# A change to a kernel

A Trainium2 kernel in raw Bass. Each change is traced through the code before it is run; then its result is given, and at the end why.

## The inputs

From the reference program:

~~~python
kernel_name = 'mk_sandwich_d1_jaxref_r4_9dda8c'
~~~

The reference program's inputs, by name, type and shape:

~~~text
L0_attn_x: float32 [1, 4096, 256]
L0_attn_ln1_g: float32 [256]
L0_attn_ln1_b: float32 [256]
L0_attn_ln2_g: float32 [256]
L0_attn_ln2_b: float32 [256]
L0_attn_att_mix_k: float32 [1, 1, 256]
L0_attn_att_mix_v: float32 [1, 1, 256]
L0_attn_att_mix_r: float32 [1, 1, 256]
L0_attn_time_decay: float32 [256]
L0_attn_time_first: float32 [256]
L0_attn_Wk: float32 [256, 256]
L0_attn_Wv: float32 [256, 256]
L0_attn_Wr: float32 [256, 256]
L0_attn_Wo: float32 [256, 256]
L0_attn_ffn_mix_k: float32 [1, 1, 256]
L0_attn_ffn_mix_r: float32 [1, 1, 256]
L0_attn_Wk_ffn: float32 [1024, 256]
L0_attn_Wr_ffn: float32 [256, 256]
L0_attn_Wv_ffn: float32 [256, 1024]
L0_ffn_w1s: float32 [256, 1024]
L0_ffn_w2s: float32 [256, 1024]
L0_ffn_w3s: float32 [1024, 256]
L0_ffn_W1: float32 [8, 256, 1024]
L0_ffn_W2: float32 [8, 256, 1024]
L0_ffn_W3: float32 [8, 1024, 256]
L0_ffn_Wg: float32 [256, 8]
~~~

## The kernel

This version passes the check below. Parts that the changes do not touch are left out, as marked.

~~~python
from contextlib import ExitStack
import concourse.bass as bass
from concourse import mybir
F32 = mybir.dt.float32
F16 = mybir.dt.float16
I32 = mybir.dt.int32
U32 = mybir.dt.uint32
ALU = mybir.AluOpType
ACT = mybir.ActivationFunctionType
AX = mybir.AxisListType
P = 128
T = 4096
C = 256
CT = C // P
F = 1024
FT = F // P
E = 8
CH = 256
TT = CH // P
NC = T // CH
NS = (T + E * (P - 1)) // P
# ... lines 22 to 29 left out
PIECE = CT * F
BIG = -1e38
GUS = 2
PAIRS = FT // 2
def wait(eng, sem, value):
    if not isinstance(value, int) or value > 0:
        eng.wait_ge(sem, value)
def build(nc, a):
    ctx = ExitStack()
    with ctx:
# ... lines 40 to 44 left out
        def S(name):
            if name not in sems:
                sems[name] = ctx.enter_context(nc.semaphore(name))
            return sems[name]
# ... lines 49 to 59 left out
        expert_w = [arena[:, b * 6 * PIECE:(b + 1) * 6 * PIECE].rearrange("p (m h n) -> p m h n", m=3, h=2)
                    for b in range(2)]
        ident = sb("ident", [P])
# ... lines 63 to 102 left out
        kf_s = sb("kf_s", [2, FT, CH], F16)
        kf = kf_s.rearrange("p h f n -> p (h f n)").bitcast(F32).rearrange("p (f n) -> p f n", f=FT)
        sh_s = sb("sh_s", [2, FT, CH], F16)
# ... lines 106 to 130 left out
        slot_f = sb("slot_f", [3, NS])
# ... lines 132 to 134 left out
        slot_row = sb("slot_row", [NS], I32)
        slot_x = [normed[0][:, 0, :], normed2[:, 0, :]]
        slot_rest = [rows[b][:, 1, 0:OFF + 1] for b in range(2)]
        slot_xs = [mix_s[b][:, :, :, 0:P] for b in range(2)]
        slot_g = [ex[:, b].rearrange("p k n -> p (k n)") for b in range(2)]
        slot_h = [kf_s[:, :, :, b * P:(b + 1) * P] for b in range(2)]
        slot_sum = [normed[1][:, b, :] for b in range(2)]
        slot_out = [normed[0][:, 1, :], normed2[:, 1, :]]
        slot_id = [row_of[b][:, 0:1] for b in range(2)]
        tp = [ps(f"tp{b}", [CT, CH]) for b in range(2)]
        up = [ps(f"up{b}", [2, CH]) for b in range(4)]
        yp = [ps(f"yp{b}", tok) for b in range(2)]
        x_tok = a["x"].rearrange("o (c t p) d -> (o c) p t d", c=NC, p=P)
# ... lines 148 to 152 left out
        pieces = [(tiles(a[n]), CT, C, flat(small[w]))
                  for n, w in (("kT", "k"), ("vT", "v"), ("rT", "r"), ("frT", "fr"))]
        pieces.append((tiles(a["gate"]), CT, E, flat(w_gate)))
        pieces.append((tiles(a["fkT"]), CT, F, flat(w_fk)))
        for m, n in enumerate(("w1s", "w2s", "w3s")):
# ... lines 158 to 165 stand in the diff
        def own_pieces(when, i, part=0):
            return range(*when.get((i, part), (0, 0))) if isinstance(i, int) else ()
        def early_piece(i, p, h):
            return [(h - 1, 0 if p == 0 else 2)] if not isinstance(i, int) or 0 <= h - 1 < E else []
        def late_piece(i, p, h):
# ... lines 171 to 173 left out
        def on(c):
            return not isinstance(c, int) or 0 <= c < NC
        def at_step(i, n):
            return isinstance(i, int) and i == n
        def chunk_steps(eng, step):
            turns = (NC - 4) // 2 - 1
            for i in range(-1, 4):
                step(i, i % 2, i // 2)
            with eng.Fori(0, turns) as turn:
                step(2 * turn + 4, 0, turn + 2)
# ... lines 184 to 192 stand in the diff
                step(2 * turn + 5, 1, turn + 2)
            for j in range(4 + 2 * turns, NS + 2):
                step(j, j % 2, j // 2)
        def is_slot(j):
            return not isinstance(j, int) or 0 <= j < NS
# ... lines 198 to 200 left out
        def _(sp):
            def load_own(n):
                src, k, width, _ = pieces[n]
# ... lines 204 to 208 left out
            def load_expert(e, m):
# ... lines 210 to 213 left out
                sp.dma_start(raw[m].rearrange("p (k n) -> p k n", k=(CT, CT, FT)[m]),
# ... lines 215 to 238 left out
            def step(i, p, h):
# ... lines 240 to 251 left out
                if at_step(i, NC - 1):
                    zeros_behind_tokens()
                if at_step(i, NC + 1):
                    zeros_at_ends()
            chunk_steps(sp, step)
            sp.wait_ge(S("zeroed"), 16 * E)
            sp.wait_ge(S("zeroed_rest"), 16 * E)
        def three(pe, out, stat, mov, first, last):
            pe.matmul(out, stat(0), mov(0), start=first, stop=False)
            pe.matmul(out, stat(0), mov(1), start=False, stop=False)
            return pe.matmul(out, stat(1), mov(0), start=False, stop=last)
        @block.tensor
        def _(pe):
            def transposes(bank, src, done):
                for t in range(TT):
                    for k in range(CT):
                        m = pe.transpose(bank[:, k, t * P:(t + 1) * P], src[:, t, k * P:(k + 1) * P], ident[:])
                m.then_inc(S(done), 1)
            def channel_major(bank, weights, x, done):
                for j in range(2):
                    for k in range(CT):
                        m = three(pe, bank[:, j, :], lambda s: weights(j, s, k), lambda s: x[:, s, k, :],
                                  k == 0, k == CT - 1)
                m.then_inc(S(done), 1)
            def token_major(bank, x, w, tiles, done, ready=None):
                for t in range(TT):
                    for k in range(tiles):
                        if ready and t == 0 and k % 2 == 0:
                            ready(k // 2)
# ... lines 281 to 286 stand in the diff
                def projection(m):
                    if not on(c0):
                        return
                    name = ("k", "v", "r")[m]
                    w = small[name]
                    if at_step(i, 0) and m == 0:
                        pe.wait_ge(S("piece_lo"), NEEDS_KVR)
                    wait(pe, S("mix_lo"), 3 * c0 + m + 1)
                    if on(c2 - 1):
                        wait(pe, S(("gu", "gelu", "gu")[m]), PAIRS * c2 - (1, 0, 0)[m])
# ... lines 297 to 300 left out
                    channel_major(up[m], lambda j, s, k: w[:, s, k, j * P:(j + 1) * P], mix_s[m], name + "_mm")
                def transpose_normed2():
                    if on(c1):
                        wait(pe, S("normed2"), TT * (c1 + 1))
                        wait(pe, S("xnT"), CT * (c0 + 1) if on(c0) else CT * NC)
                        transposes(tp[1], normed2, "t2_mm")
                def transpose_xf():
                    if on(c2):
                        wait(pe, S("xf"), TT * (c2 + 1))
                        wait(pe, S("placed"), c2)
                        transposes(tp[0], rows[p][:, :, XF:XF + C], "t4_mm")
                def transpose_next():
                    if on(i + 1):
                        wait(pe, S("normed"), TT * (i + 2))
                        wait(pe, S("xn2T"), CT * c0)
                        transposes(tp[1], normed[1 - p], "t0_mm")
                def gate():
                    if not on(c2):
                        return
                    if at_step(i, 2):
                        pe.wait_ge(S("piece_lo"), NEEDS_SHARED)
                    wait(pe, S("xf_lo"), c2 + 1)
                    for t in range(TT):
                        for k in range(CT):
                            m = three(pe, tp[0][:, 0, t * E:(t + 1) * E],
                                      lambda s: xf_s[:, s, k, t * P:(t + 1) * P],
                                      lambda s: w_gate[:, s, k, :], k == 0, k == CT - 1)
                    m.then_inc(S("gate_mm"), 1)
                def ranks():
                    if not on(c2):
                        return
                    if at_step(i, 2):
                        pe.wait_ge(S("triangle"), 3)
                    wait(pe, S("onehot"), TT * (c2 + 1))
                    rank = tp[0][:, 1, 0:TT * E].rearrange("p (t e) -> p t e", t=TT)
                    total = tp[0][:, 1, TT * E:2 * TT * E].rearrange("p (t e) -> p t e", t=TT)
# ... lines 337 to 344 left out
                def shared_of(g, mat, bank, done):
                    channel_major(bank, lambda j, s, k: shared_w[:, mat, s, k * F + (2 * g + j) * P:
                                                                 k * F + (2 * g + j + 1) * P], xf_s, done)
                def shared_gate(g):
# ... lines 349 to 353 left out
                    if g >= 2:
                        if on(c1):
                            wait(pe, S("relu"), 4 * c1 + 2 * g - 3)
                        else:
                            wait(pe, S("gelu"), PAIRS * c2 + g - 1)
                    elif g == 0:
                        if on(c2 - 1):
                            wait(pe, S("gelu"), PAIRS * c2 - 1)
# ... lines 362 to 365 left out
                    else:
                        wait(pe, S("gelu"), PAIRS * c2)
                    shared_of(g, 0, up[(3 + 2 * g) % 4], "sh_gate_mm")
                def shared_up(g):
                    if not on(c2):
                        return
                    if g >= 2:
                        if on(c1):
                            wait(pe, S("relu"), 4 * c1 + 2 * g - 2)
                        else:
                            wait(pe, S("gu"), PAIRS * c2 + g - 1)
                    elif on(c0):
                        wait(pe, S(("dist", "er")[g]), c0 + 1)
                    else:
                        wait(pe, S("gu"), PAIRS * c2 + g - 1)
                    shared_of(g, 1, up[(4 + 2 * g) % 4], "sh_up_mm")
# ... lines 382 to 389 left out
                def channel_mix_up(q):
                    if not on(c1):
                        return
                    if at_step(i, 1):
                        pe.wait_ge(S("piece_lo"), NEEDS_FFN)
                    wait(pe, S("mix2_lo"), 2 * c1 + 2)
                    if on(c2):
                        wait(pe, S(("gelu", "gu")[q % 2]), PAIRS * c2 + q // 2 + 1)
                    elif q and on(c0):
                        wait(pe, S(("dist", "val", "er")[q - 1]), c0 + 1)
                    channel_major(up[(3 + q) % 4],
                                  lambda j, s, k: w_fk[:, s, k, (2 * q + j) * P:(2 * q + j + 1) * P],
                                  mix2_s[0], "fk_mm")
                def channel_mix_down(q):
                    if not on(c1):
                        return
                    if at_step(i, 1) and q == 0:
                        pe.wait_ge(S("fv_in"), 16)
                    if q == 0:
                        wait(pe, S("y_sh"), c1 - 1)
                    wait(pe, S("kf"), 4 * c1 + q + 1)
                    for f in (2 * q, 2 * q + 1):
                        pe.matmul(yp[1][:, 0, :], kf[:, f, 0:P], w_fv[:, f, :], start=(f == 0), stop=(f == FT - 1))
                    if q == 3:
                        for f in range(FT):
                            m = pe.matmul(yp[1][:, 1, :], kf[:, f, P:CH], w_fv[:, f, :], start=(f == 0),
                                          stop=(f == FT - 1))
                        m.then_inc(S("fv_mm"), 1)
                def output():
                    if not on(c0):
                        return
                    if at_step(i, 0):
                        pe.wait_ge(S("o_in"), 16)
                    wait(pe, S("rw"), c0 + 1)
                    wait(pe, S("sig"), c0)
                    for t in range(TT):
                        for k in range(CT):
                            m = pe.matmul(yp[0][:, t, :], val[:, k, t * P:(t + 1) * P], w_o[:, k, :], start=(k == 0),
                                          stop=(k == CT - 1))
                    m.then_inc(S("wo_mm"), 1)
                def shared_down():
                    if not on(c2):
                        return
                    if at_step(i, 2):
                        pe.wait_ge(S("piece_lo"), N_OWN)
                    wait(pe, S("x3a"), c1 + 1 if on(c1) else NC)
                    token_major(yp[1], sh_s, lambda s, k: shared_w[:, 2, s, k * C:(k + 1) * C], FT, "sh_dn_mm",
                                lambda g: wait(pe, S("sh_lo"), PAIRS * c2 + g + 1))
# ... lines 438 to 442 left out
                gate()
                shared_gate(0)
                if at_step(i, NC + 1):
                    ranks()
                shared_gate(1)
                shared_up(0)
                shared_up(1)
                receptance()
                channel_mix_up(0)
# ... lines 452 to 502 stand in the diff
            def own_hi(n):
                _, k, width, dst = pieces[n]
                b = OWN_BUFFER[n]
                act.wait_ge(S(f"piece_in{b}"), 16 * own_in_raw(b, n + 1))
# ... lines 507 to 519 left out
            def channel_norm(dst, bank, g, b, c, mm, done, mixes, n_mix, halo):
                wait(act, S(mm), c + 1)
# ... lines 522 to 537 left out
            for n in own_pieces(OWN_HI, -2):
# ... lines 539 to 547 left out
            def step(i, p, h):
                c0, c1, c2 = i, i - 1, i - 2
                def value():
                    if on(c0):
                        wait(act, S("wo_mm"), c0)
                        wait(act, S("v_mm"), c0 + 1)
                        act.activation(val[:], up[1][:], ACT.Copy).then_inc(S("val"), 1)
                def receptance():
                    if on(c0):
                        wait(act, S("rw"), c0)
                        wait(act, S("r_mm"), c0 + 1)
                        act.activation(er[:], up[2][:], ACT.Exp, scale=-1 / WS).then_inc(S("er"), 1)
# ... lines 560 to 580 left out
                def xf_hi():
                    if on(c2):
                        wait(act, S("t4_mm"), c2 + 1)
                        wait(act, S("sh_up_mm"), PAIRS * c2)
                        act.activation(xf_s[:, 0], tp[0][:], ACT.Copy).then_inc(S("xf_hi"), 1)
# ... lines 586 to 604 left out
                def sigmoid():
                    if on(c1):
                        wait(act, S("r2_mm"), c1 + 1)
                        wait(act, S("x1"), TT * c1)
                        act.activation(gate_r[:], yp[0][:], ACT.Tanh, scale=0.5 / WS).then_inc(S("sig"), 1)
                def gelu(g):
                    if on(c2):
                        wait(act, S("sh_gate_mm"), PAIRS * c2 + g + 1)
                        wait(act, S("sh_lo"), PAIRS * c2 + g + 1 - GUS)
                        act.activation(gu[g % GUS][:], up[(3 + 2 * g) % 4][:], ACT.Gelu,
                                       scale=1 / WS).then_inc(S("gelu"), 1)
                def sh_hi(g):
                    if on(c2):
                        wait(act, S("gu"), PAIRS * c2 + g + 1)
                        wait(act, S("sh_dn_mm"), c2)
                        act.activation(sh_s[:, 0, 2 * g:2 * g + 2, :], gu[g % GUS][:],
                                       ACT.Copy).then_inc(S("sh_hi"), 1)
# ... lines 622 to 631 left out
                def xf():
                    if on(c1):
                        b = 1 - p
                        wait(act, S("inv3"), c1 + 1)
                        normalized(rows[b][:, :, XF:XF + C], rows[b][:, :, X1:X1 + C], 3, 1, 7, "xf")
                def own(part):
                    for n in own_pieces(OWN_HI, i, part):
                        own_hi(n)
# ... lines 640 to 648 left out
                def y_shared():
                    if on(c2):
                        wait(act, S("sh_dn_mm"), c2 + 1)
                        wait(act, S(f"scattered{p}"), 16 * TT * (h - 1))
                        act.activation(rows[p][:, :, SHARED:SHARED + C], yp[1][:], ACT.Copy,
                                       scale=1 / (WS * HS)).then_inc(S("y_sh"), 1)
                own(0)
# ... lines 656 to 665 left out
                own(1)
                gelu(0)
                gelu(1)
                if not at_step(i, -1):
                    ln0(i + 1, 1 - p)
                relu_up(0)
                square(0)
                sh_hi(0)
                xnT_norm()
                sh_hi(1)
# ... lines 676 to 699 stand in the diff
                    second_slot()
            def expert_of(n):
                return act.value_load(slot_expert[0:1, bass.ds(n, 1)], min_val=0, max_val=E - 1)
            def rows_of(n):
                return bass.ds(act.value_load(slot_row[0:1, bass.ds(n, 1)], min_val=0, max_val=E * REGION - P), P)
            def load_weights(n, b, part, used, value):
                e = expert_of(n)
                fresh = None
                if not isinstance(n, int) or n >= 2:
                    fresh = e != expert_of(n - 2)
                wait(act, S(used), value)
                if part == 2:
                    dst, src = expert_w[b][:, 2], w_split[bass.ds(e, 1), :, 2]
                else:
                    def half(w):
                        return w.rearrange("p m h (k n) -> p (m h k) n", k=CT)[:, :, part * F // 2:(part + 1) * F // 2]
                    dst = half(expert_w[b][:, 0:2])
                    src = half(w_split[bass.ds(e, 1), :, 0:2].rearrange("e p m h n -> (e p) m h n"))
                act.dma_start(dst, src, cond=fresh).then_inc(S(f"slot_w{part}_{b}"), 16)
            def load_x(n, b):
# ... lines 720 to 738 stand in the diff
                    act.activation(slot_xs[1 - b][:, 0], tp[1 - b][:, :, 0:P], ACT.Copy).then_inc(S("slot_x_hi"), 1)
                if is_slot(j + 3):
                    load_x(j + 3, 1 - b)
                if is_slot(j):
                    load_weights(j, b, 2, "slot_dn", j - 1)
                    for q in range(2):
                        wait(act, S("slot_up"), 2 * j + q + 1)
                        wait(act, S("slot_h_lo"), 2 * j + q - 1)
                        act.activation(slot_g[q], up[2 * q][:].rearrange("p k n -> p (k n)"), ACT.Gelu,
                                       scale=1 / WS).then_inc(S("slot_gelu"), 1)
                        if is_slot(j + 2):
                            load_weights(j + 2, b, q, "slot_up", 2 * j + q + 1)
                        wait(act, S("slot_g"), 2 * j + q + 1)
                        wait(act, S("slot_dn"), j - 1)
                        act.activation(slot_h[b][:, 0, q * FT // 2:(q + 1) * FT // 2, :],
                                       slot_g[q].rearrange("p (f n) -> p f n", n=P),
                                       ACT.Copy).then_inc(S("slot_h_hi"), 1)
                    if at_step(j, 0):
                        act.wait_ge(S("scattered_rest"), 16 * TT * 2)
                        act.wait_ge(S("zeroed_rest"), 16 * E)
# ... lines 759 to 765 stand in the diff
                wait(dve, sem, value)
                if not isinstance(value, int):
                    dve.memset(hold_dve[:], 0.0)
            dve.memset(neg_half[:], -0.5).then_inc(S("const"), 1)
            dve.memset(eps[:], EPS).then_inc(S("const"), 1)
# ... lines 771 to 773 left out
            def own_lo(n):
                _, k, width, dst = pieces[n]
# ... lines 776 to 816 left out
            def carry_and_top(c):
# ... lines 818 to 820 left out
                for k in range(CT):
                    dve.tensor_tensor_scan(out=top[:, k, 1:CH + 1], data0=neg_decay[:, k, :], data1=up[0][:, k, :],
                                           initial=top[:, k, 0:1], op0=ALU.add, op1=ALU.max).then_inc(S("top"), 1)
            def distances(c):
                wait(dve, S("top"), CT * (c + 1))
                dve.tensor_tensor(dist[:], up[0][:], top[:, :, 0:CH], ALU.subtract).then_inc(S("dist"), 1)
# ... lines 827 to 870 left out
            def x2_sum(c, b):
# ... lines 872 to 874 left out
                for t in range(TT):
                    dve.scalar_tensor_tensor(out=x2[:, t, :], in0=normed[b][:, t, :], scalar=spread[b][:, t:t + 1],
                                             in1=yp[0][:, t, :], op0=ALU.mult, op1=ALU.add).then_inc(S("x2"), 1)
# ... lines 878 to 880 left out
            def x3_gate(c):
                wait(dve, S("sig"), c + 1)
                wait(dve, S("fv_mm"), c + 1)
                dve.scalar_tensor_tensor(out=gate_r[:], in0=gate_r[:], scalar=1.0, in1=yp[1][:],
                                         op0=ALU.add, op1=ALU.mult).then_inc(S("x3a"), 1)
            def x3_sum(c):
                wait(dve, S("x3a"), c + 1)
                dve.scalar_tensor_tensor(out=gate_r[:], in0=gate_r[:], scalar=0.5 * WS, in1=x2[:],
                                         op0=ALU.mult, op1=ALU.add).then_inc(S("x3"), 1)
            def x3_moments(c):
                wait(dve, S("x3"), c + 1)
                moments(2, gate_r, c)
            def x1_sum(c, b, h):
                wait(dve, S("inv2"), c + 1)
                wait(dve, S("x_res"), 16 * (c + 1))
                wait(dve, S(f"scattered{b}"), 16 * TT * h)
                x1 = rows[b][:, :, X1:X1 + C]
                for t in range(TT):
                    dve.scalar_tensor_tensor(out=x1[:, t, :], in0=gate_r[:, t, :], scalar=inv[2][:, 1, t:t + 1],
                                             in1=x_res[:, t, :], op0=ALU.mult, op1=ALU.add).then_inc(S("x1"), 1)
            def x1_moments(c, b):
                wait(dve, S("x1"), TT * (c + 1))
                moments(3, rows[b][:, :, X1:X1 + C], c)
# ... lines 904 to 907 left out
            def gate(c):
                CHOICE = 2 * TT + 1
                logit = tp[0][:, 0, 0:TT * E].rearrange("p (t e) -> p t e", t=TT)
                held(S("gate_mm"), c + 1)
                for t in range(TT):
                    dve.max(best[:, t, :], logit[:, t, :]).then_inc(S("choice"), 1)
                held(S("choice"), CHOICE * c + TT)
                for t in range(TT):
                    dve.max_index(best_at[:, t, :], best[:, t, :], logit[:, t, :]).then_inc(S("choice"), 1)
                wait(dve, S("choice"), CHOICE * c + 2 * TT)
                dve.tensor_copy(best_f[:], best_at[:, :, 0]).then_inc(S("choice"), 1)
                wait(dve, S("choice"), CHOICE * (c + 1))
                for t in range(TT):
                    dve.tensor_scalar(onehot[:, t, :], iota_e[:], best_f[:, t:t + 1], None,
                                      ALU.is_equal).then_inc(S("onehot"), 1)
            def placing(c, b, h):
# ... lines 924 to 935 left out
                dve.tensor_copy(row_of[b][:], row_f[:]).then_inc(S("placed"), 1)
# ... lines 937 to 943 left out
            for n in own_pieces(OWN_LO, -2):
# ... lines 945 to 954 left out
            def step(i, p, h):
                c0, c1, c2 = i, i - 1, i - 2
                def shared(g):
                    if on(c2):
                        wait(dve, S("gelu"), PAIRS * c2 + g + 1)
                        wait(dve, S("sh_up_mm"), PAIRS * c2 + g + 1)
                        dve.scalar_tensor_tensor(out=gu[g % GUS][:], in0=up[(4 + 2 * g) % 4][:], scalar=HS / WS,
                                                 in1=gu[g % GUS][:], op0=ALU.mult,
                                                 op1=ALU.mult).then_inc(S("gu"), 1)
                def xf_lo():
                    if on(c2):
                        wait(dve, S("xf_hi"), c2 + 1)
                        dve.tensor_tensor(xf_s[:, 1], tp[0][:], xf_s[:, 0], ALU.subtract).then_inc(S("xf_lo"), 1)
                def own(part):
                    for n in own_pieces(OWN_LO, i, part):
                        own_lo(n)
# ... lines 971 to 973 left out
                def late_lo():
                    for e, m in late_piece(i, p, h):
                        expert_lo(e, m)
                def parts():
                    if at_step(i, NC + 1):
                        for part in range(3):
                            dve.tensor_scalar(part_f[:, part, :], row_f[:], 3.0, float(part), ALU.mult,
# ... lines 981 to 988 left out
                if on(i + 1) and not at_step(i, -1):
# ... lines 990 to 993 left out
                if at_step(i, NC + 1):
                    gate(c2)
                    placing(c2, p, h - 1)
                    dve.wait_ge(S("next_row"), NC)
# ... lines 998 to 1003 stand in the diff
                    early_lo(i, p, h)
# ... lines 1005 to 1029 stand in the diff
                if on(i + 1):
                    mix0(i + 1, 1 - p, 0)
                if on(c0):
# ... lines 1033 to 1055 stand in the diff
                    placing(c2, p, h - 1)
                if at_step(i, NC - 1):
                    zeros_after()
                if on(c1):
                    next_ids(c1, 1 - p)
                if at_step(i, NC):
                    early_lo(NC + 1, 1, h)
                    dve.wait_ge(S("num"), NC)
                    dve.wait_ge(S("denominator"), 4 * NC)
                    dve.memset(zero_rest, 0.0).then_inc(S("zero_rest"), 1)
                own(2)
            def zeros_after():
                dve.wait_ge(S("normed"), TT * NC)
                dve.memset(zero_row, 0.0).then_inc(S("zero_row"), 1)
                dve.wait_ge(S("next_row"), NC - 2)
# ... lines 1071 to 1079 left out
            EXPERT, FIRST, SCRATCH = range(3)
            def slots_of_experts():
                dve.wait_ge(S("next_row"), NC)
# ... lines 1083 to 1098 left out
            def places_of_slots():
                then(dve.tensor_scalar(expert_row[:, GAP, 0:E - 1], expert_row[:, SLOTS, 0:E - 1], float(-P),
                                       float(REGION), ALU.mult, ALU.add))
                before()
                def per_slot(row):
                    return expert_row[:, row, 0:E - 1].unsqueeze(1).broadcast_to([P, NS, E - 1])
                then(dve.tensor_tensor(behind[:, :, 0:E - 1], iota_s[:, :, 0:E - 1], per_slot(ENDS), ALU.is_ge))
                before()
                then(dve.tensor_reduce(slot_f[:, EXPERT, :], behind[:, :, 0:E - 1], AX.X, ALU.add))
                then(dve.tensor_tensor(skipped[:, :, 0:E - 1], behind[:, :, 0:E - 1], per_slot(GAP), ALU.mult))
                before()
                then(dve.tensor_reduce(slot_f[:, SCRATCH, :], skipped[:, :, 0:E - 1], AX.X, ALU.add))
                before()
                then(dve.scalar_tensor_tensor(out=slot_f[:, FIRST, :], in0=iota_s[:, :, 0], scalar=float(P),
                                              in1=slot_f[:, SCRATCH, :], op0=ALU.mult, op1=ALU.add))
            def last_slots():
                before()
                then(dve.tensor_scalar(slot_f[:, SCRATCH, :], slot_f[:, FIRST, :], next_row[:, 0, E - 1:E], None,
                                       ALU.subtract))
                before()
                then(dve.scalar_tensor_tensor(out=slot_f[:, SCRATCH, :], in0=iota_s[:, :, 0],
                                              scalar=expert_row[:, ENDS, E - 1:E], in1=slot_f[:, SCRATCH, :],
                                              op0=ALU.is_ge, op1=ALU.mult))
                before()
# ... lines 1123 to 1130 stand in the diff
                    n = j - 2
                    wait(dve, S("slot_inv"), n + 1)
                    wait(dve, S(f"slot_stored{b}"), 16 * (h - 1))
                    dve.tensor_scalar(slot_sum[b], slot_sum[b], mv[b][:, 0, 0:1], inv[b][:, 1, 0:1],
                                      ALU.subtract, ALU.mult).then_inc(S("slot_norm"), 1)
                    wait(dve, S("slot_norm"), n + 1)
                    dve.scalar_tensor_tensor(out=slot_out[b], in0=slot_sum[b],
                                             scalar=slot_rest[b][:, OFF - SHARED:OFF - SHARED + 1],
                                             in1=slot_rest[b][:, X1 - SHARED:X1 - SHARED + C], op0=ALU.subtract,
# ... lines 1140 to 1142 left out
                if is_slot(j + 1):
                    wait(dve, S("slot_x_hi"), j + 2)
                    dve.tensor_tensor(slot_xs[1 - b][:, 1], tp[1 - b][:, :, 0:P], slot_xs[1 - b][:, 0],
                                      ALU.subtract).then_inc(S("slot_x_lo"), 1)
                if is_slot(j):
                    for q in range(2):
                        wait(dve, S("slot_gelu"), 2 * j + q + 1)
                        dve.scalar_tensor_tensor(out=slot_g[q], in0=up[2 * q + 1][:].rearrange("p k n -> p (k n)"),
                                                 scalar=HS / WS, in1=slot_g[q], op0=ALU.mult,
                                                 op1=ALU.mult).then_inc(S("slot_g"), 1)
                if is_slot(j - 1):
                    n, o = j - 1, 1 - b
                    wait(dve, S("slot_dn"), n + 1)
                    wait(dve, S(f"slot_rest_in{o}"), 16 * (h + b))
                    dve.scalar_tensor_tensor(out=slot_sum[o], in0=yp[o][:, 0, :], scalar=1 / (WS * HS),
                                             in1=slot_rest[o][:, 0:C], op0=ALU.mult,
                                             op1=ALU.add).then_inc(S("slot_sum"), 1)
                    wait(dve, S("slot_sum"), n + 1)
                    dve.bn_stats(stats[o][:, 0, :], slot_sum[o]).then_inc(S("slot_stats"), 1)
                    held(S("slot_stats"), n + 1)
                    dve.bn_aggr(mv[o][:, 0, :], stats[o][:, 0, :]).then_inc(S("slot_mv"), 1)
            slot_steps(dve, slot_step)
        @block.gpsimd
        def _(pool):
# ... lines 1167 to 1170 left out
            pool.memset(ident[:], 0.0).then_inc(S("ident"), 1)
            pool.wait_ge(S("ident"), 1)
            pool.affine_select(out=ident[:], in_=ident[:], compare_op=ALU.not_equal, fill=1.0, base=0,
                               pattern=[[-1, P]], channel_multiplier=1).then_inc(S("ident"), 1)
# ... lines 1175 to 1238 left out
            def step(i, p, h):
# ... lines 1240 to 1254 left out
                def sh_lo(g):
                    if on(c2):
                        wait(pool, S("sh_hi"), PAIRS * c2 + g + 1)
# ... lines 1258 to 1267 left out
                def inverse2():
                    if on(c1):
                        inverse(2, c1, eps_ws)
                def offset2():
                    if on(c1):
                        offsets(c1, 1 - p, h + p - 1)
                def inverse3():
                    if on(c1):
                        inverse(3, c1, eps)
                def scatter_part(part, done):
                    for t in range(TT):
                        pool.indirect_dma_start(
                            out=routed_rows.rearrange("r (n d) -> (r n) d", n=3),
                            out_offset=bass.IndirectOffsetOnAxis(ap=part_of[:, part, t:t + 1], axis=0),
                            in_=rows[p][:, t, part * PART:(part + 1) * PART], in_offset=None).then_inc(S(done), 16)
                def scatter():
                    if on(c2) and not at_step(i, NC + 1):
                        if at_step(i, NC):
                            pool.wait_ge(S("zeroed"), 16 * E)
                        wait(pool, S("placed"), c2 + 1)
# ... lines 1288 to 1294 left out
                def scatter_expert_input():
                    if at_step(i, NC + 1):
# ... lines 1297 to 1299 left out
                        scatter_part(2, "scattered_xf")
                def scatter_rest():
                    if at_step(i, NC + 1):
# ... lines 1303 to 1305 left out
                delta2_of()
                inverse0()
                now_of()
                scatter_expert_input()
# ... lines 1310 to 1324 stand in the diff
            def slot_step(j, b, h):
                if is_slot(j - 2):
                    n = j - 2
                    wait(pool, S("slot_mv"), n + 1)
# ... lines 1329 to 1339 left out
                if is_slot(j):
                    for q in range(2):
                        wait(pool, S("slot_h_hi"), 2 * j + q + 1)
                        hs = slot_h[b][:, :, q * FT // 2:(q + 1) * FT // 2, :]
                        pool.tensor_tensor(hs[:, 1], slot_g[q].rearrange("p (f n) -> p f n", n=P), hs[:, 0],
                                           ALU.subtract).then_inc(S("slot_h_lo"), 1)
            slot_steps(pool, slot_step)
# ... lines 1347 to 1351 left out
def kernel(**inputs):
# ... lines 1353 to 1355 left out
    given = {"x": inputs["L0_attn_x"], "gate": inputs["L0_ffn_Wg"]}
# ... lines 1357 to 1368 left out
    aps["out"] = nc.dram_tensor("out_0", (1, T, C), F32, kind="ExternalOutput").ap()
# ... lines 1370 to 1372 left out
~~~

## The check

Each version is built for the chip and then run in the instruction-level simulator with its race detector on. The run must end, and the outputs must be finite and agree with the reference within bounds. A version can fail by a data race, a semaphore race, a deadlock, NaN or inf, wrong values, a read of memory that it has not written, or a refusal by the build. The simulator fills memory that was never written with NaN and refuses most reads of bytes that still belong to an earlier tile. The race detector takes semaphore waits and drains, with what follows from them, as order. Queue order serves between TensorE's matmuls and transposes, except in the row-tile case below; on another engine it does not order a compute instruction's write after an earlier compute instruction's read, whatever the distance. It also counts as data races, when nothing orders them, two engines on one PSUM bank and 32-partition quadrant, reads included; two matmuls from different row tiles of one tiling mode into one bank and quadrant; and two Pool instructions in which different Q7 cores both read or both write the same 16 partitions, the cores being counted from each operand's start partition. A wait on an engine's compute instruction covers its earlier compute instructions. Most reads of SBUF or PSUM bytes last written under another tensor's name are refused, padding included.

## Change 1, to the kernel above

~~~diff
--- before.py
+++ after.py
@@ -158,8 +158,8 @@
             pieces.append((tiles(a[n]), (CT, CT, FT)[m], (F, F, C)[m], shared_w[:, m]))
         N_OWN = len(pieces)
         NEEDS_KVR, NEEDS_FFN, NEEDS_SHARED = 3, 6, 8
-        OWN_HI = {(-2, 0): (0, 3), (-1, 2): (3, 4), (0, 0): (4, 6), (1, 1): (6, 8), (1, 2): (8, 9)}
-        OWN_LO = {(-2, 0): (0, 3), (-1, 1): (3, 4), (0, 0): (4, 6), (1, 1): (6, 8), (1, 2): (8, 9)}
+        OWN_HI = {(-2, 0): (0, 3), (-1, 2): (3, 4), (0, 0): (4, 6), (0, 2): (6, 8), (1, 2): (8, 9)}
+        OWN_LO = {(-2, 0): (0, 3), (-1, 1): (3, 4), (0, 1): (4, 6), (0, 2): (6, 7), (1, 0): (7, 8), (1, 2): (8, 9)}
         OWN_LOADS = {(-1, 0): (4, 6), (0, 0): (6, 9)}
         OWN_BUFFER = [0, 1, 2, 4, 0, 1, 3, 4, 2]
         own_raw = raw + [c.rearrange("p h n -> p (h n)").bitcast(F32) for c in cut]
@@ -184,9 +184,9 @@
                 step(2 * turn + 5, 1, turn + 2)
             for i in range(4 + 2 * turns, NC + 2):
                 step(i, i % 2, i // 2)
-        def slot_steps(eng, step):
+        def slot_steps(eng, step, first=-1):
             turns = (NS - 7) // 2
-            for j in range(-1, 4):
+            for j in range(first, 4):
                 step(j, j % 2, j // 2)
             with eng.Fori(0, turns) as turn:
                 step(2 * turn + 4, 0, turn + 2)
@@ -281,6 +281,34 @@
                         m = three(pe, bank[:, t, :], lambda s: x[:, s, k, t * P:(t + 1) * P],
                                   lambda s: w(s, k), k == 0, k == tiles - 1)
                 m.then_inc(S(done), 1)
+            def slot_step(j, b, h):
+                if is_slot(j + 1):
+                    wait(pe, S(f"slot_x_in{1 - b}"), 16 * (h + b + 1))
+                    wait(pe, S("slot_x_lo"), j)
+                    for k in range(CT):
+                        m = pe.transpose(tp[1 - b][:, k, 0:P], slot_x[1 - b][:, k * P:(k + 1) * P], ident[:])
+                    m.then_inc(S("slot_t"), 1)
+                if is_slot(j):
+                    wait(pe, S("slot_x_lo"), j + 1)
+                    for q in range(2):
+                        wait(pe, S(f"slot_w{q}_{b}"), 16 * (h + 1))
+                        wait(pe, S("slot_g"), 2 * j + q - 1)
+                        for m in range(2):
+                            for g in range(FT // 2):
+                                f = q * FT // 2 + g
+                                for k in range(CT):
+                                    mm = three(pe, up[2 * q + m][:].rearrange("p k n -> p (k n)")[:, g * P:(g + 1) * P],
+                                               lambda s: expert_w[b][:, m, s, k * F + f * P:k * F + (f + 1) * P],
+                                               lambda s: slot_xs[b][:, s, k, :], k == 0, k == CT - 1)
+                        mm.then_inc(S("slot_up"), 1)
+                if is_slot(j - 1):
+                    wait(pe, S(f"slot_w2_{1 - b}"), 16 * (h + b))
+                    wait(pe, S("slot_h_lo"), 2 * j)
+                    wait(pe, S("slot_sum"), j - 2)
+                    for f in range(FT):
+                        mm = three(pe, yp[1 - b][:, 0, :], lambda s: slot_h[1 - b][:, s, f, :],
+                                   lambda s: expert_w[1 - b][:, 2, s, f * C:(f + 1) * C], f == 0, f == FT - 1)
+                    mm.then_inc(S("slot_dn"), 1)
             pe.wait_ge(S("ident"), 2)
             def step(i, p, h):
                 c0, c1, c2 = i, i - 1, i - 2
@@ -452,51 +480,34 @@
                 channel_mix_up(1)
                 transpose_next()
                 channel_mix_up(2)
-                channel_mix_down(0)
-                shared_gate(2)
-                shared_up(2)
-                channel_mix_up(3)
-                channel_mix_down(1)
-                shared_gate(3)
-                channel_mix_down(2)
-                channel_mix_down(3)
-                shared_up(3)
-                output()
-                if not at_step(i, NC + 1):
+                if at_step(i, NC):
+                    channel_mix_up(3)
                     ranks()
+                    for q in range(4):
+                        channel_mix_down(q)
+                    for g in (2, 3):
+                        shared_gate(g)
+                        shared_up(g)
+                else:
+                    channel_mix_down(0)
+                    shared_gate(2)
+                    shared_up(2)
+                    channel_mix_up(3)
+                    channel_mix_down(1)
+                    shared_gate(3)
+                    channel_mix_down(2)
+                    channel_mix_down(3)
+                    shared_up(3)
+                    output()
+                    if not at_step(i, NC + 1):
+                        ranks()
+                if at_step(i, NC + 1):
+                    pe.wait_ge(S("placed"), NC)
+                    slot_step(-1, 1, -1)
                 shared_down()
             chunk_steps(pe, step)
-            def slot_step(j, b, h):
-                if is_slot(j + 1):
-                    wait(pe, S(f"slot_x_in{1 - b}"), 16 * (h + b + 1))
-                    wait(pe, S("slot_x_lo"), j)
-                    for k in range(CT):
-                        m = pe.transpose(tp[1 - b][:, k, 0:P], slot_x[1 - b][:, k * P:(k + 1) * P], ident[:])
-                    m.then_inc(S("slot_t"), 1)
-                if is_slot(j):
-                    wait(pe, S("slot_x_lo"), j + 1)
-                    for q in range(2):
-                        wait(pe, S(f"slot_w{q}_{b}"), 16 * (h + 1))
-                        wait(pe, S("slot_g"), 2 * j + q - 1)
-                        for m in range(2):
-                            for g in range(FT // 2):
-                                f = q * FT // 2 + g
-                                for k in range(CT):
-                                    mm = three(pe, up[2 * q + m][:].rearrange("p k n -> p (k n)")[:, g * P:(g + 1) * P],
-                                               lambda s: expert_w[b][:, m, s, k * F + f * P:k * F + (f + 1) * P],
-                                               lambda s: slot_xs[b][:, s, k, :], k == 0, k == CT - 1)
-                        mm.then_inc(S("slot_up"), 1)
-                if is_slot(j - 1):
-                    wait(pe, S(f"slot_w2_{1 - b}"), 16 * (h + b))
-                    wait(pe, S("slot_h_lo"), 2 * j)
-                    wait(pe, S("slot_sum"), j - 2)
-                    for f in range(FT):
-                        mm = three(pe, yp[1 - b][:, 0, :], lambda s: slot_h[1 - b][:, s, f, :],
-                                   lambda s: expert_w[1 - b][:, 2, s, f * C:(f + 1) * C], f == 0, f == FT - 1)
-                    mm.then_inc(S("slot_dn"), 1)
-            pe.wait_ge(S("placed"), NC)
             pe.wait_ge(S("y_sh"), NC)
-            slot_steps(pe, slot_step)
+            slot_steps(pe, slot_step, 0)
         @block.scalar
         def _(act):
             act.dma_start(vec[:, 0:DECAY, :], a["columns"]).then_inc(S("vec_in"), 16)
@@ -676,24 +687,31 @@
                 relu_up(1)
                 sigmoid()
                 square(1)
-                gelu(2)
+                if at_step(i, NC + 1):
+                    first_slot()
+                if not at_step(i, NC):
+                    gelu(2)
                 relu_up(2)
                 square(2)
                 relu_up(3)
                 square(3)
-                sh_hi(2)
+                if not at_step(i, NC):
+                    sh_hi(2)
                 late_hi()
                 mix_hi(0)
                 mix_hi(1)
+                if at_step(i, NC):
+                    gelu(2)
+                    sh_hi(2)
                 gelu(3)
                 sh_hi(3)
                 own(2)
                 early_hi()
-                if at_step(i, NC + 1):
-                    first_slot()
                 exp_table()
                 mix_hi(2)
                 ln2()
+                if at_step(i, NC + 1):
+                    slot_step(-1, 1, -1)
                 y_shared()
                 xf()
                 if at_step(i, NC + 1):
@@ -720,19 +738,18 @@
                 act.dma_start(slot_x[b], routed_rows[rows_of(n), XF:XF + C]).then_inc(S(f"slot_x_in{b}"), 16)
             def first_slot():
                 act.wait_ge(S("slot_table"), 2)
+                act.wait_ge(S("scattered_xf"), 16 * TT)
+                act.wait_ge(S("scattered0"), 16 * TT * (NC // 2))
+                act.wait_ge(S("scattered1"), 16 * TT * (NC // 2 - 1))
+                load_x(0, 0)
                 for m in range(3):
                     act.wait_ge(S(f"expert_out{m}"), 16 * E)
                 for part in range(2):
-                    load_weights(0, 0, part, "sh_up_mm", PAIRS * NC)
-                act.wait_ge(S("scattered_xf"), 16 * TT)
-                act.wait_ge(S("scattered0"), 16 * TT * (NC // 2))
-                act.wait_ge(S("scattered1"), 16 * TT * (NC // 2 - 1))
-                for n in range(2):
-                    load_x(n, n)
+                    load_weights(0, 0, part, "sh_up_mm", PAIRS * NC - 2)
+                load_x(1, 1)
             def second_slot():
                 for part in range(2):
                     load_weights(1, 1, part, "sh_up_mm", PAIRS * NC)
-            chunk_steps(act, step)
             def slot_step(j, b, h):
                 if is_slot(j + 1):
                     wait(act, S("slot_t"), j + 2)
@@ -759,7 +776,8 @@
                     at = rows_of(j)
                     wait(act, S("slot_done"), j - 1)
                     act.dma_start(slot_rest[b], routed_rows[at, 0:OFF + 1]).then_inc(S(f"slot_rest_in{b}"), 16)
-            slot_steps(act, slot_step)
+            chunk_steps(act, step)
+            slot_steps(act, slot_step, 0)
         @block.vector
         def _(dve):
             def held(sem, value):
@@ -998,6 +1016,8 @@
                     dve.tensor_copy(end_at[:], next_row[:, 0, :]).then_inc(S("end_at"), 1)
                     parts()
                     slots_of_experts()
+                    places_of_slots()
+                    last_slots()
                 if on(c0):
                     scan_b(c0)
                 if not at_step(i, NC + 1):
@@ -1005,25 +1025,27 @@
                 if on(c1):
                     mix2_lo(c1, 1)
                     mix2_lo(c1, 0)
-                own(0)
                 if on(c0):
                     kept(c0)
                     den_old(c0)
                 shared(0)
-                if at_step(i, NC + 1):
-                    places_of_slots()
                 shared(1)
-                if at_step(i, NC + 1):
-                    last_slots()
                 if on(c0):
                     den_now(c0)
                     scan_a(c0)
                     den_r(c0)
                     num_old(c0)
+                own(0)
                 if on(i + 1):
                     halo(xnT, i + 1, 1 - p, "halo", "xnT")
                 if on(c0):
                     divide(c0)
+                if at_step(i, NC):
+                    gate(c2)
+                    late_lo()
+                    x3_gate(c1)
+                    x3_sum(c1)
+                    x3_moments(c1)
                 shared(2)
                 if on(c0):
                     num(c0)
@@ -1033,23 +1055,27 @@
                     rw(c0)
                 if on(i + 1):
                     mix0(i + 1, 1 - p, 1)
-                if on(c2) and not at_step(i, NC + 1):
+                if on(c2) and not at_step(i, NC) and not at_step(i, NC + 1):
                     gate(c2)
-                late_lo()
+                if not at_step(i, NC):
+                    late_lo()
                 if on(i + 1):
                     mix0(i + 1, 1 - p, 2)
                 own(1)
-                if on(c1):
+                if on(c1) and not at_step(i, NC):
                     x3_gate(c1)
                     x3_sum(c1)
+                if at_step(i, NC):
+                    x1_sum(c1, 1 - p, h + p - 1)
+                    x1_moments(c1, 1 - p)
                 shared(3)
                 if on(c0):
                     x2_sum(c0, p)
-                if on(c1):
+                if on(c1) and not at_step(i, NC):
                     x3_moments(c1)
                 if on(c0):
                     x2_moments(c0)
-                if on(c1):
+                if on(c1) and not at_step(i, NC):
                     x1_sum(c1, 1 - p, h + p - 1)
                     x1_moments(c1, 1 - p)
                 if on(c2) and not at_step(i, NC + 1):
@@ -1123,8 +1149,8 @@
                 then(dve.tensor_tensor(slot_f[:, FIRST, :], slot_f[:, FIRST, :], slot_f[:, SCRATCH, :],
                                        ALU.subtract))
                 before()
+                dve.tensor_copy(slot_row[:], slot_f[:, FIRST, :]).then_inc(S("slot_table"), 1)
                 dve.tensor_copy(slot_expert[:], slot_f[:, EXPERT, :]).then_inc(S("slot_table"), 1)
-                dve.tensor_copy(slot_row[:], slot_f[:, FIRST, :]).then_inc(S("slot_table"), 1)
             chunk_steps(dve, step)
             def slot_step(j, b, h):
                 if is_slot(j - 2):
@@ -1310,15 +1336,22 @@
                 sh_lo(0)
                 delta_of()
                 sh_lo(1)
+                if at_step(i, NC):
+                    inverse2()
+                    offset2()
                 sh_lo(2)
                 mix_lo(0)
                 mix_lo(1)
+                if at_step(i, NC):
+                    inverse3()
                 sh_lo(3)
-                inverse2()
-                offset2()
+                if not at_step(i, NC):
+                    inverse2()
+                    offset2()
                 inverse1()
                 mix_lo(2)
-                inverse3()
+                if not at_step(i, NC):
+                    inverse3()
                 scatter()
                 scatter_rest()
             chunk_steps(pool, step)
~~~

### Trace

1. The diff, in order.
 - OWN_HI/OWN_LO: moves the splits of pieces 4 to 7 (`raw`, `cut`, `piece_lo`).
 - `slot_steps`: a `first` argument.
 - PE: `slot_step` is defined earlier. At step NC there is a new order over `up[0..3]`, `yp[1]` and `tp[0]`. At NC+1, `slot_step(-1, 1, -1)` runs before `shared_down`.
 - ACT: at NC, `gelu(2)`/`sh_hi(2)` come later. At NC+1, `first_slot` comes earlier and its wait drops to `PAIRS * NC - 2`; `slot_step(-1)` comes before `y_shared`.
 - DVE: slot tables earlier, `own(0)` later, gate/x3/x1 at NC earlier, the two `slot_table` copies swapped.
 - Pool: at NC, `inverse2`, `offset2` and `inverse3` come earlier.

2. Pieces. Constants: NC=16, PAIRS=4, NS=5112//128=39. HI order is 0-2, 3, 4-5, 6-7, 8; LO order is 0-2, 3, 4-5, 6, 7, 8, so the counts stay monotone. Does a PE need arrive too early? `NEEDS_KVR`=3 at i=0 is met at -2. `NEEDS_FFN`=6 at i=1 is met in DVE `own(1)` of step 0. `NEEDS_SHARED`=8 at i=2 is met by piece 7 at (1,0). `N_OWN` at i=2 is met at (1,2).
 Can a split wait for a load that waits for it? SP loads 6-8 at step 0 into buffers 3, 4 and 2, whose earlier holders are pieces 3 and 2, split at -1 and -2. Pieces 4 and 5 leave buffers 0 and 1 in step 0. No cycle appears; the bodies of `load_own` and `own_lo` are left out.

3. PE at i=16 (c1=15, c2=14). `channel_mix_up(3)` writes `up[2]`, last holding `shared_up(1)`. Its wait is `gu` >= 4*14+3//2+1 = 58, which is `shared(1)`. `channel_mix_up(2)` in `up[1]` waits `gelu` >= 58, `gelu(1)`. `shared_gate(2)` in `up[3]` waits `relu` >= 61 (q=0); `shared_up(2)` in `up[0]` waits 62 (q=1); `shared_gate(3)` in `up[1]` waits 63 (q=2); `shared_up(3)` in `up[2]` waits 64 (q=3). Every bank's last reader is named, and the new order leaves the pairing intact.

4. `ranks()` at NC writes `tp[0][:, 1]` while DVE may be reading logits in the same bank. It waits `onehot` >= 2*15 = 30, and those increments follow `choice` through waits, so the logit reads are over. `output()` is absent from this branch, but c0=16 makes it empty.

5. Deadlock at NC? DVE runs `shared(0)`, `shared(1)`, `gate(14)`, `late_lo`, `x3_gate`, `x3_sum`, `x3_moments`, `shared(2)`. `gate` needs `gate_mm`, issued early. PE then passes `ranks` and needs `kf` 61..64 for the down matmuls. ACT gives those through `square(0..3)`. Its `sh_hi(0)` and `sh_hi(1)` need `gu` 57 and 58, already issued before `gate`. `late_hi` follows `square(3)`, whose `fk_mm` needs `gu` 58 and no later `gu`. Thus `late_lo` is fed, `fv_mm`=16 arrives, and `sig` comes from ACT before `square(1)`.
 ACT then runs `gelu(2)`, with `sh_gate_mm` 59 after the down matmuls and `sh_lo` >= 57. Pool did `sh_lo(0)` and `sh_lo(1)` before `inverse2`, so 57 and also the 58 for `gelu(3)` are free of the new block.

6. Pool and DVE at NC. `inverse2` follows `x3_moments(15)`, which does not need `sh_lo(2)`. `x1_sum(15, 1, 7)` waits `inv2` 16 and `scattered1` >= 16*2*7 = 224; odd chunks 1..13 number seven. `shared(3)` comes after `x1_moments`, and Pool's `inverse3` comes before `sh_lo(3)`; nothing that `x1_moments` needs comes from `sh_lo(3)`. `x2` is read by `x3_sum`, and no `x2_sum` exists at NC. The order closes. The bodies of `inverse` and `offsets` are left out.

7. ACT at NC+1 (c2=15). `first_slot` needs `slot_table` 2: DVE runs gate, placing and the tables before `shared(0)`, and PE gives `ranks` after `shared_gate(0)`. It needs `scattered0` 256 (eight even chunks), `scattered1` 224 and `scattered_xf` 32. The last is issued by Pool before `sh_lo(0)`.
 `expert_out` needs all pieces stored, yet `early_hi` stands later in this step. Does the last piece's hi part come from there? DVE performs `early_lo(NC + 1, 1, h)` at the end of step NC. ACT cannot pass `sh_hi(0)` of NC+1 until DVE's `shared(0)` gives `gu` 61, which follows that `early_lo`. The hi part therefore had to be issued before, or the old version would stop. The piece is finished before `first_slot`.

8. `load_weights(0, 0, part, "sh_up_mm", 62)` fills m=0,1 of `expert_w[0]`, arena 0..4*PIECE. `sh_up_mm` 62 is `shared_up(1)` of chunk 15. PE completes matmuls in program order, so every small-weight, `w_fk` and gate matmul is over, but `shared_gate(2)`, `shared_gate(3)`, `shared_up(2)` and `shared_up(3)` still read `shared_w[:, 0:2]`. Does `shared_w` lie in arena half 0? The arena lines are left out. `second_slot` keeps 64 for half 1, which fits shared weights there; the printed lines show no overlap with half 0. This stays the open risk.
 Does the wait of 62 come? `shared_up(0)` and `shared_up(1)` need `gu` 59 and 60, earlier counts, and `shared_gate(1)` needs `gelu` 60. It comes.

9. `load_x(0, 0)` writes `normed[0][:, 0]`. Its last chunk, 14, is long consumed, and the `slot_table` wait covers DVE. `load_x(1, 1)` writes `normed2[:, 0]`, read by the PE transposes of chunk 15 at NC; the `sh_up_mm` 62 wait now precedes it. The zeros from `zero_row` go out before `scattered0` reaches 256, as Pool waits `zeroed` at NC.

10. PE `slot_step(-1, 1, -1)`: `slot_x_in0` >= 16*(-1+1+1) = 16, then transposes into `tp[0]`. `placed` >= 16 covers DVE's rank reads. ACT waits `slot_t` >= 1, copies to `slot_xs[0]`, and issues `load_x(2, 0)`, which takes `slot_x_in0` to 32. That DMA follows `slot_t`, which follows PE's wait of 16, so no foreign increment can meet it. It reads only XF columns, all scattered by step 7. `mix_s[0]` had its last reader in chunk 15's k projection.
 Does ACT block `y_shared`? PE posts `slot_t` before `shared_down` and needs only the earlier load.

11. The rest of the slots: PE and ACT start at 0, DVE and Pool at -1, so each slot is still done once. DVE waits `slot_x_hi` >= 1. PE `slot_step(0)` writes `tp[1]` and `up[0..3]` after `y_sh` >= 16. ACT reaches that increment after `gelu(3)` and `sh_hi(3)`, hence after DVE's `shared(3)`. Swapping the two copies keeps both behind `before()`, and ACT waits for 2. The moved `def` blocks precede their calls.

12. Slot tables before `shared(0)`: DVE loses its `sh_up_mm` 61 wait in front of `behind` and `skipped`, but `placing(15)` already follows PE's `ranks` of NC+1, which is later than all PE work of NC.

13. Weighing: all counts and cycles close on printed lines. The riskiest new access is the weight load at `sh_up_mm` 62, closed for earlier matmuls by PE's program order and open only for the hidden arena map. The forecast is a pass.

Verdict before the run: it passes the check (chance of passing: 77 in 100).

### Result

The version passed the check. It also gave the right result on a Trainium2 chip.

## Why change 1 passed

A near version deadlocked:

~~~text
DeadlockException: Deadlock detected!
simulate(): machine quiescent with 43 timeline(s) still parked — deadlock:
  core 0 I-3044: parked on SemWait { wait: SyncWait { sync_type: semaphore, id: 161, ant_name: Some("sh_lo"), wait_mode: sem_ge_imm, wait_value: Some(60), wait_reg: None }, receive_overhead_ns: 29 }
  core 0 I-3061: parked on DeviceAcq
~~~

From that version to this one:

~~~diff
--- before.py
+++ after.py
@@ -1337,13 +1337,20 @@
                 delta_of()
                 sh_lo(1)
+                if at_step(i, NC):
+                    inverse2()
+                    offset2()
                 sh_lo(2)
                 mix_lo(0)
                 mix_lo(1)
+                if at_step(i, NC):
+                    inverse3()
                 sh_lo(3)
-                inverse2()
-                offset2()
+                if not at_step(i, NC):
+                    inverse2()
+                    offset2()
                 inverse1()
                 mix_lo(2)
-                inverse3()
+                if not at_step(i, NC):
+                    inverse3()
                 scatter()
                 scatter_rest()
~~~

The place most easily broken is step NC (i=16, c1=15, c2=14), where DVE now runs `x1_sum(c1, 1 - p, h + p - 1)` before `shared(3)`. `x1_sum` waits for `inv2` >= 16, which chunk 15's `inverse2()` on Pool should supply.

In the near version that call stands behind `sh_lo(3)`. `sh_lo(3)` waits for `sh_hi` >= 4*14+3+1 = 60; ACT's `sh_hi(3)` waits for `gu` >= 60; that is `shared(3)`, queued on DVE behind `x1_sum`. The circle is complete. The message names `sh_lo` >= 60 but no engine; likely it is PE's `shared_down`, at PAIRS*14+3+1 = 60, a victim of the circle.

The passing version puts `inverse2()` and `offset2()` under `if at_step(i, NC):` before `sh_lo(2)`. Pool then needs only `x3_moments`, which DVE issues before `shared(2)`. That chain needs `fv_mm` and `sig`, which need no later `sh_lo`: at NC ACT runs `sigmoid()` and `square(0..3)` before `gelu(2)`, and PE issues the down matmuls before `shared_gate(2)`. `gelu(2)` and `gelu(3)` wait for `sh_lo` 57 and 58, given by `sh_lo(0)` and `sh_lo(1)`. By the printed code, the `inverse3()` move is not needed against this circle, since `x1_moments` does not wait for it; that variant is not run.

The deciding rule comes from the code: each engine here stops in its instruction order at an unmet wait, so a producer queued behind its own consumer's chain never runs.

The trace in hindsight. The forecast was right. Step 6 decided it, with step 5: `inverse2` follows `x3_moments(15)` and needs no `sh_lo(2)`, while `gelu(2)` and `gelu(3)` need only counts 57 and 58. Step 6 did not spell out the circle through `sh_hi` 60 and `gu` 60 that the move avoids.

Step 8 rested on left-out arena lines; the pass settles that doubt for the simulator, and the chip run gave the right result. Steps 2 and 6 also leaned on the unseen bodies of `load_own`, `own_lo`, `inverse` and `offsets`; no failure came from them. Step 7 inferred the last piece's order from the old version's progress, which the result bears out.

To carry over. When one engine's consumer, such as `x1_sum`, is moved ahead of another of its outputs, follow the producer's queue on the other engine and check that nothing in front of the awaited increment needs that later output, at the one step where the order differs.
